# A change to a kernel

A Trainium2 kernel in raw Bass. Each change is traced through the code before it is run; then its result is given, and at the end why.

## The inputs

The reference program's inputs, by name, type and shape:

~~~text
dense_ctx: float32 [2048, 16]
ids: int32 [2048, 27]
tbl_0: float32 [1000, 128]
tbl_1: float32 [12500, 128]
tbl_2: float32 [125000, 128]
tbl_3: float32 [1250, 128]
tbl_4: float32 [1000, 128]
tbl_5: float32 [1250, 128]
tbl_6: float32 [1000, 128]
tbl_7: float32 [1250, 128]
tbl_8: float32 [1250, 128]
tbl_9: float32 [12500, 128]
tbl_10: float32 [12500, 128]
tbl_11: float32 [12500, 128]
tbl_12: float32 [1000, 128]
tbl_13: float32 [12500, 128]
tbl_14: float32 [1250, 128]
tbl_15: float32 [12500, 128]
tbl_16: float32 [12500, 128]
tbl_17: float32 [1000, 128]
tbl_18: float32 [1000, 128]
tbl_19: float32 [1250, 128]
tbl_20: float32 [12500, 128]
tbl_21: float32 [1250, 128]
tbl_22: float32 [1250, 128]
tbl_23: float32 [1250, 128]
tbl_24: float32 [1000, 128]
tbl_25: float32 [1250, 128]
tbl_26: float32 [1000, 128]
W_top1: float32 [367, 512]
b_top1: float32 [512]
W_top2: float32 [512, 256]
b_top2: float32 [256]
W_top3: float32 [256, 1]
~~~

## The kernel

This version passes the check below.

~~~python
import concourse.bass as bass
from concourse import mybir
F32 = mybir.dt.float32
BF16 = mybir.dt.bfloat16
F16 = mybir.dt.float16
I32 = mybir.dt.int32
ALU = mybir.AluOpType
ACT = mybir.ActivationFunctionType
P = 128
QUAD = 32
NF = 27
D = 128
BATCH = 2048
TILES = BATCH // P
PAIRS = TILES // 2
CTX = 16
H1, H2 = 512, 256
C1, C2 = H1 // P, H2 // P
SG = 4
RG = 8
ROUNDS = P // (SG * RG)
NJ = NF - 1
JS = 7
PICKED = (17, 18, 26, 24, 0, 12)
NPICK = len(PICKED)
GATHERED = [f for f in range(NF) if f not in PICKED]
VOCAB = 1000
VP = 125
VC = VOCAB // VP
PARTS = 3
NHOT = 3
TG = 4
GROUPS = [GATHERED[n:n + TG] for n in range(0, len(GATHERED), TG)]
NTG = len(GROUPS)
assert len(GROUPS[-1]) + 2 <= TG
FIRST_TILE = [("rows", 0), ("rows", 1), ("rows", 2), ("rows", 3), ("pick", 0), ("pick", 1),
              ("rows", 4), ("pick", 2), ("pick", 3), ("rows", 5), ("pick", 4), ("pick", 5)]
SECOND_TILE = [("rows", g) for g in range(NTG)]
HALF = (len(FIRST_TILE) + len(SECOND_TILE)) // 2
HALF_FIRST = len(FIRST_TILE) // 2
assert 2 * HALF == len(FIRST_TILE) + len(SECOND_TILE) and len(FIRST_TILE) % 2 == 0
def runs(features):
    out = []
    for k, f in enumerate(features):
        if out and out[-1][1] + out[-1][2] == f:
            out[-1] = (out[-1][0], out[-1][1], out[-1][2] + 1)
        else:
            out.append((k, f, 1))
    return out
def emb_count(i, h, kind, k):
    n = len(FIRST_TILE) + SECOND_TILE.index((kind, k)) if h else FIRST_TILE.index((kind, k))
    return 2 * HALF * i + n + 1
def build(nc, dense_ctx, ids, tables, W1, b1, W2, b2, W3, out):
    ids_tiles = ids.rearrange("(p t) f -> p t f", t=TILES)
    ctx_tiles = dense_ctx.rearrange("(p t) c -> p t c", t=TILES)
    ids_rows = nc.dram_tensor("ids_rows", (NPICK, BATCH), F16, kind="Internal").ap()
    from contextlib import ExitStack
    stack = ExitStack()
    with stack:
        def sb(name, shape, dt=F32):
            return stack.enter_context(nc.sbuf_tensor(name, shape, dt))
        def ps(name, shape):
            return stack.enter_context(nc.psum_tensor(name, shape, F32))
        def sem(name):
            return stack.enter_context(nc.semaphore(name))
        ids_sb = [sb(f"ids_{h}", [P, NF], I32) for h in range(2)]
        ctx_sb = sb("ctx_sb", [P, 2, CTX])
        rows = [sb(f"rows_{h}", [P, len(GATHERED), D]) for h in range(2)]
        embT = sb("embT", [P, 2 * P, QUAD])
        dots = sb("dots", [P, JS, 2 * P])
        w1_sb = sb("w1_sb", [P, JS, H1])
        w2_sb = sb("w2_sb", [P, C1, H2])
        w3_sb = sb("w3_sb", [P, C2])
        b1_sb = sb("b1_sb", [P, C1])
        b2_sb = sb("b2_sb", [P, C2])
        h1_sb = sb("h1_sb", [P, C1, 2 * P])
        h2_sb = sb("h2_sb", [P, C2, 2 * P])
        y_sb = sb("y_sb", [P, TILES])
        ident = sb("ident", [P, P])
        ids_all = sb("ids_all", [P, TILES, NF], I32)
        ids_f32 = sb("ids_f32", [P, NPICK, TILES])
        ids_f16 = sb("ids_f16", [NPICK * TILES, P], F16)
        ids_bc = sb("ids_bc", [P, NPICK, BATCH], F16)
        row_of_i32 = sb("row_of_i32", [P, VC], I32)
        row_of = sb("row_of", [P, VC])
        table_f32 = [sb(f"table_f32_{n}", [P, VC * D]) for n in range(2)]
        table_rest = sb("table_rest", [P, VC * D])
        parts = sb("parts", [P, NPICK, PARTS, VC * D], BF16)
        hot = sb("hot", [P, NHOT, VC, 2 * P], BF16)
        pE = [ps(f"pE_{n}", [P, TG, P]) for n in range(2)]
        pG = [ps(f"pG_{n}", [P, RG, P]) for n in range(2)]
        pM = [ps(f"pM_{n}", [P, 2, 2 * P]) for n in range(2)]
        pY = pM[0][:, 1, 0:2]
        pI = pM[0][:, 0, 0:P]
        w_loaded = sem("w_loaded")
        ids_all_loaded = sem("ids_all_loaded")
        ids_cast = sem("ids_cast")
        ids_turned = sem("ids_turned")
        ids_f16_made = sem("ids_f16_made")
        ids_rows_stored = sem("ids_rows_stored")
        ids_bc_loaded = sem("ids_bc_loaded")
        row_of_steps = sem("row_of_steps")
        table_loaded = [sem(f"table_loaded_{n}") for n in range(2)]
        part_v = sem("part_v")
        part_s = sem("part_s")
        w1_zeroed = sem("w1_zeroed")
        ident_steps = sem("ident_steps")
        zeroed = sem("zeroed")
        ids_loaded = [sem(f"ids_loaded_{h}") for h in range(2)]
        ctx_loaded = sem("ctx_loaded")
        arrived = [[sem(f"arrived_{h}_{g}") for g in range(NTG)] for h in range(2)]
        rows_free = sem("rows_free")
        tiles_begun = sem("tiles_begun")
        hot_made = sem("hot_made")
        emb_ready = sem("emb_ready")
        embT_v = sem("embT_v")
        embT_s = sem("embT_s")
        multiplied = sem("multiplied")
        dots_v = sem("dots_v")
        dots_s = sem("dots_s")
        h1_summed = sem("h1_summed")
        h1_v, h1_s = sem("h1_v"), sem("h1_s")
        h2_summed = sem("h2_summed")
        h2_v, h2_s = sem("h2_v"), sem("h2_s")
        y_summed = sem("y_summed")
        y_copied = sem("y_copied")
        stored = sem("stored")
        W_DMAS = (NF - 1) + 1 + 4
        block = stack.enter_context(nc.Block())
        @block.sync
        def _(sp):
            def load_ids(h, i):
                sp.dma_start(ids_sb[h][:, :], ids_tiles[:, 2 * i + h, :]).then_inc(ids_loaded[h], 16)
            def load_ctx(i):
                sp.dma_start(ctx_sb[:, :, :], ctx_tiles[:, bass.ds(2 * i, 2), :]).then_inc(ctx_loaded, 16)
            def load_table(k):
                sp.dma_start(table_f32[k % 2][0:VP, :], tables[PICKED[k]].rearrange("(p c) d -> p (c d)", c=VC))\
                  .then_inc(table_loaded[k % 2], 16)
            load_ids(0, 0)
            sp.dma_start(ids_all[:, :, :], ids_tiles).then_inc(ids_all_loaded, 16)
            load_table(0)
            load_table(1)
            load_ids(1, 0)
            load_ctx(0)
            sp.wait_ge(ids_f16_made, 1)
            sp.dma_start(ids_rows.rearrange("f (t p) -> (f t) p", p=P), ids_f16[:, :]).then_inc(ids_rows_stored, 16)
            sp.wait_ge(ids_rows_stored, 16)
            sp.dma_start(ids_bc[:, :, :], ids_rows.partition_broadcast(P)).then_inc(ids_bc_loaded, 16)
            for k in range(2, NPICK):
                sp.wait_ge(part_v, 2 * (k - 2) + 1)
                sp.wait_ge(part_s, 2 * (k - 2) + 1)
                load_table(k)
            sp.wait_ge(w1_zeroed, 1)
            for j in range(1, NF):
                r, s, first = j // JS, j % JS, j * (j - 1) // 2
                sp.dma_start(w1_sb[QUAD * r:QUAD * r + j, s, :], W1[first:first + j, :]).then_inc(w_loaded, 16)
            sp.dma_start(w1_sb[0:CTX, 0, :], W1[NF * (NF - 1) // 2:, :]).then_inc(w_loaded, 16)
            sp.dma_start(w2_sb[:, :, :], W2.rearrange("(c p) n -> p c n", p=P)).then_inc(w_loaded, 16)
            sp.dma_start(w3_sb[:, :], W3.rearrange("(c p) o -> p (c o)", p=P),
                         allow_slow_non_contiguous=True).then_inc(w_loaded, 16)
            sp.dma_start(b1_sb[:, :], b1.rearrange("(c p) -> p c", p=P),
                         allow_slow_non_contiguous=True).then_inc(w_loaded, 16)
            sp.dma_start(b2_sb[:, :], b2.rearrange("(c p) -> p c", p=P),
                         allow_slow_non_contiguous=True).then_inc(w_loaded, 16)
            with sp.Fori(1, PAIRS) as i:
                for h in range(2):
                    sp.wait_ge(emb_ready, emb_count(i - 1, h, "rows", NTG - 1))
                    load_ids(h, i)
                load_ctx(i)
            sp.wait_ge(y_copied, PAIRS + 1)
            sp.dma_start(out.rearrange("(p t) o -> p (t o)", t=TILES), y_sb[:, :]).then_inc(stored, 16)
            sp.wait_ge(stored, 16)
        @block.gpsimd
        def _(pool):
            def gather_pair(i, first):
                for h in range(2):
                    if not first:
                        pool.wait_ge(emb_ready, emb_count(i - 1, h, "rows", NTG - 1))
                        pool.sem_inc(rows_free, 1)
                    pool.wait_ge(ids_loaded[h], 16 * i + 16)
                    pool.sem_inc(tiles_begun, 1)
                    for g in range(NTG):
                        for k, f in enumerate(GROUPS[g]):
                            pool.indirect_dma_start(
                                rows[h][:, TG * g + k, :], None, tables[f],
                                bass.IndirectOffsetOnAxis(ids_sb[h][:, f:f + 1], 0),
                            ).then_inc(arrived[h][g], 16)
            pool.memset(ident[:, :], 0.0).then_inc(ident_steps, 1)
            pool.iota(row_of_i32[:, :], [[1, VC]], base=0, channel_multiplier=VC).then_inc(row_of_steps, 1)
            pool.wait_ge(ident_steps, 1)
            pool.affine_select(out=ident[:, :], in_=ident[:, :], compare_op=ALU.not_equal, fill=1.0,
                               base=0, pattern=[[-1, P]], channel_multiplier=1).then_inc(ident_steps, 1)
            gather_pair(0, True)
            with pool.Fori(1, PAIRS) as i:
                gather_pair(i, False)
        @block.tensor
        def _(pe):
            def bank_free(n, i, first):
                if n >= 2 or not first:
                    pe.wait_ge((embT_v, embT_s)[n % 2], HALF * i + n // 2)
            def transpose_group(h, g, n, i, first=False):
                pe.wait_ge(arrived[h][g], 16 * len(GROUPS[g]) * (i + 1))
                bank_free(n, i, first)
                for k in range(len(GROUPS[g])):
                    last = nc.tensor.transpose(pE[n % 2][:, k, :], rows[h][:, TG * g + k, :], ident[:, :])
                if g == NTG - 1 and h == 1:
                    pe.wait_ge(ctx_loaded, 16 * i + 16)
                    for k in range(2):
                        last = nc.tensor.transpose(pE[n % 2][0:CTX, TG - 2 + k, :], ctx_sb[:, k, :], ident[:, :])
                last.then_inc(emb_ready, 1)
            def pick(k, n, i, first=False):
                pe.wait_ge(hot_made, NPICK * i + k + 1)
                bank_free(n, i, first)
                for c in range(VC):
                    for part in range(PARTS):
                        last = nc.tensor.matmul(
                            pE[n % 2][:, 0:2, :].rearrange("p a b -> p (a b)"), parts[0:VP, k, part, D * c:D * c + D],
                            hot[0:VP, k % NHOT, c, :], start=(c + part == 0), stop=(c == VC - 1 and part == PARTS - 1))
                last.then_inc(emb_ready, 1)
            def multiply_round(h, k, i, first=False):
                if k == 0:
                    pe.wait_ge(embT_v, HALF * i + (HALF_FIRST, HALF)[h])
                    pe.wait_ge(embT_s, HALF * i + (HALF_FIRST, HALF)[h])
                if not (first and k < 2):
                    pe.wait_ge(dots_v, 2 * ROUNDS * i + ROUNDS * h + k - 1)
                    pe.wait_ge(dots_s, 2 * ROUNDS * i + ROUNDS * h + k - 1)
                for n in range(RG):
                    s = P * h + SG * (RG * k + n)
                    last = nc.tensor.matmul(
                        pG[k % 2][:, n, 0:SG * NJ],
                        embT[:, s:s + SG, :].rearrange("p s f -> p (s f)"),
                        embT[:, s:s + SG, 1:NF], start=True, stop=True)
                last.then_inc(multiplied, 1)
            def layer1(i):
                pe.wait_ge(dots_v, 2 * ROUNDS * (i + 1))
                pe.wait_ge(dots_s, 2 * ROUNDS * (i + 1))
                pe.wait_ge(y_copied, i + 1)
                for c in range(C1):
                    for s in range(JS):
                        last = nc.tensor.matmul(pM[c // 2][:, c % 2, :], w1_sb[:, s, P * c:P * c + P], dots[:, s, :],
                                                start=(s == 0), stop=(s == JS - 1))
                    if c % 2:
                        last.then_inc(h1_summed, 1)
            def layer2(i):
                pe.wait_ge(h1_s, 2 * i + 2)
                pe.wait_ge(h1_v, 2 * i + 2)
                for c in range(C2):
                    for k in range(C1):
                        last = nc.tensor.matmul(pM[c][:, 0, :], w2_sb[:, k, P * c:P * c + P], h1_sb[:, k, :],
                                                start=(k == 0), stop=(k == C1 - 1))
                    last.then_inc(h2_summed, 1)
            def layer3(i):
                pe.wait_ge(h2_s, i + 1)
                pe.wait_ge(h2_v, i + 1)
                for h in range(2):
                    for k in range(C2):
                        last = nc.tensor.matmul(pY[:, h:h + 1], h2_sb[:, k, P * h:P * h + P],
                                                w3_sb[:, k:k + 1], start=(k == 0), stop=(k == C2 - 1))
                last.then_inc(y_summed, 1)
            def first_tile(i, first):
                for n, (kind, k) in enumerate(FIRST_TILE):
                    if kind == "rows":
                        transpose_group(0, k, n, i, first)
                        if not first and k < ROUNDS:
                            multiply_round(1, k, i - 1)
                    else:
                        pick(k, n, i, first)
            def second_tile(i, first):
                for g in range(NTG):
                    transpose_group(1, g, len(FIRST_TILE) + g, i, first)
                    if g == 0 and not first:
                        layer1(i - 1)
                    if 1 <= g <= ROUNDS:
                        multiply_round(0, g - 1, i, first)
                    if g == 2 and not first:
                        layer2(i - 1)
                    if g == 3 and not first:
                        layer3(i - 1)
            pe.wait_ge(ident_steps, 2)
            pe.wait_ge(ids_cast, 1)
            nc.tensor.transpose(pI[0:NPICK * TILES, :], ids_f32[:, :, :].rearrange("p f t -> p (f t)"), ident[:, :])\
                .then_inc(ids_turned, 1)
            pe.wait_ge(part_v, 2 * NPICK)
            pe.wait_ge(part_s, 2 * NPICK)
            first_tile(0, True)
            pe.wait_ge(zeroed, 2)
            second_tile(0, True)
            pe.wait_ge(w_loaded, 16 * W_DMAS)
            with pe.Fori(1, PAIRS) as i:
                first_tile(i, False)
                second_tile(i, False)
            for g in range(ROUNDS):
                multiply_round(1, g, PAIRS - 1)
            layer1(PAIRS - 1)
            layer2(PAIRS - 1)
            layer3(PAIRS - 1)
        def copy_dots(copy, h, k, quadrants, done):
            for q in quadrants:
                for r in range(4):
                    j0, j1 = max(JS * r, 1), min(JS * r + JS, NF)
                    s0 = P * h + SG * RG * k + q
                    last = copy(
                        dots[QUAD * r:QUAD * r + QUAD, j0 - JS * r:j1 - JS * r, s0:s0 + SG * RG - SG + 1:SG]
                        .rearrange("p j n -> p n j"),
                        pG[k % 2][QUAD * q:QUAD * q + QUAD, :, NJ * q + j0 - 1:NJ * q + j1 - 1])
            last.then_inc(done, 1)
        def copy_embeddings(copy, bank, h, kind, k, done):
            if kind == "pick":
                f = PICKED[k]
                last = copy(embT[:, :, f], bank[:, 0:2, :].rearrange("p a b -> p (a b)"))
            else:
                if h == 1 and k == NTG - 1:
                    copy(dots[0:CTX, 0, :], bank[0:CTX, TG - 2:TG, :].rearrange("p a b -> p (a b)"))
                for at, f, count in runs(GROUPS[k]):
                    last = copy(embT[:, P * h:P * h + P, f:f + count].rearrange("p s f -> p f s"),
                                bank[:, at:at + count, :])
            last.then_inc(done, 1)
        @block.vector
        def _(dve):
            def copy_bank(h, n, kind, k, i):
                if n % 2 == 0:
                    dve.wait_ge(emb_ready, 2 * HALF * i + n + 1)
                    copy_embeddings(nc.vector.tensor_copy, pE[0], h, kind, k, embT_v)
            def make_hot(k, i, first):
                if k >= NHOT:
                    dve.wait_ge(emb_ready, emb_count(i, 0, "pick", k - NHOT))
                elif not first:
                    dve.wait_ge(emb_ready, emb_count(i - 1, 0, "pick", k + NHOT * ((NPICK - 1 - k) // NHOT)))
                for c in range(VC):
                    last = nc.vector.tensor_scalar(hot[0:VP, k % NHOT, c, :], ids_bc[0:VP, k, bass.ds(2 * P * i, 2 * P)],
                                                   row_of[0:VP, c:c + 1], None, ALU.is_equal)
                last.then_inc(hot_made, 1)
            def copy_round(h, k, i):
                dve.wait_ge(multiplied, 2 * ROUNDS * i + ROUNDS * h + k + 1)
                copy_dots(nc.vector.tensor_copy, h, k, (0, 1), dots_v)
            def relu1(i):
                dve.wait_ge(h1_summed, 2 * i + 2)
                for c in (2, 3):
                    nc.vector.tensor_scalar(h1_sb[:, c, :], pM[1][:, c % 2, :], b1_sb[:, c:c + 1], 0.0, ALU.add, ALU.max)\
                        .then_inc(h1_v, 1)
            def relu2(i):
                dve.wait_ge(h2_summed, C2 * i + 2)
                nc.vector.tensor_scalar(h2_sb[:, 1, :], pM[1][:, 0, :], b2_sb[:, 1:2], 0.0, ALU.add, ALU.max)\
                    .then_inc(h2_v, 1)
            def copy_y(i):
                dve.wait_ge(y_summed, i + 1)
                nc.vector.tensor_copy(y_sb[:, bass.ds(2 * i, 2)], pY).then_inc(y_copied, 1)
            def first_tile(i, first):
                if first:
                    make_hot(0, i, first)
                    make_hot(1, i, first)
                for n, (kind, k) in enumerate(FIRST_TILE):
                    if kind == "pick" and k + 2 < NPICK:
                        make_hot(k + 2, i, first)
                    copy_bank(0, n, kind, k, i)
                    if kind == "rows" and not first and k < ROUNDS:
                        copy_round(1, k, i - 1)
                        if k % 2:
                            make_hot(k // 2, i, first)
            def second_tile(i, first):
                for g in range(NTG):
                    copy_bank(1, len(FIRST_TILE) + g, "rows", g, i)
                    if g == 0 and not first:
                        relu1(i - 1)
                    if 1 <= g <= ROUNDS:
                        copy_round(0, g - 1, i)
                    if g == 2 and not first:
                        relu2(i - 1)
                    if g == 3 and not first:
                        copy_y(i - 1)
            dve.wait_ge(ids_all_loaded, 16)
            for k, f in enumerate(PICKED):
                last = nc.vector.tensor_copy(ids_f32[:, k, :], ids_all[:, :, f])
            last.then_inc(ids_cast, 1)
            dve.wait_ge(row_of_steps, 1)
            nc.vector.tensor_copy(row_of[:, :], row_of_i32[:, :]).then_inc(row_of_steps, 1)
            nc.vector.memset(w1_sb[:, :, :], 0.0).then_inc(w1_zeroed, 1)
            nc.vector.memset(embT[:, :, NF:QUAD], 0.0).then_inc(zeroed, 1)
            nc.vector.memset(dots[:, :, :], 0.0).then_inc(zeroed, 1)
            nc.vector.memset(y_sb[:, :], 0.0).then_inc(y_copied, 1)
            for k in range(NPICK):
                table = table_f32[k % 2][0:VP, :]
                if k:
                    dve.wait_ge(part_v, 2 * k)
                dve.wait_ge(part_s, 2 * k + 1)
                nc.vector.tensor_tensor(table_rest[0:VP, :], table, parts[0:VP, k, 0, :], ALU.subtract)\
                    .then_inc(part_v, 1)
                dve.wait_ge(part_s, 2 * k + 2)
                nc.vector.tensor_tensor(parts[0:VP, k, 2, :], table_rest[0:VP, :], parts[0:VP, k, 1, :], ALU.subtract)\
                    .then_inc(part_v, 1)
            dve.wait_ge(row_of_steps, 2)
            dve.wait_ge(ids_bc_loaded, 16)
            first_tile(0, True)
            second_tile(0, True)
            dve.wait_ge(w_loaded, 16 * W_DMAS)
            with dve.Fori(1, PAIRS) as i:
                first_tile(i, False)
                second_tile(i, False)
            for g in range(ROUNDS):
                copy_round(1, g, PAIRS - 1)
            relu1(PAIRS - 1)
            relu2(PAIRS - 1)
            copy_y(PAIRS - 1)
        @block.scalar
        def _(act):
            def copy_bank(h, n, kind, k, i):
                if n % 2 == 1:
                    act.wait_ge(emb_ready, 2 * HALF * i + n + 1)
                    copy_embeddings(nc.scalar.copy, pE[1], h, kind, k, embT_s)
            def copy_round(h, k, i):
                act.wait_ge(multiplied, 2 * ROUNDS * i + ROUNDS * h + k + 1)
                copy_dots(nc.scalar.copy, h, k, (2, 3), dots_s)
            def relu1(i):
                act.wait_ge(h1_summed, 2 * i + 1)
                for c in (0, 1):
                    nc.scalar.activation(h1_sb[:, c, :], pM[0][:, c, :], ACT.Relu, bias=b1_sb[:, c:c + 1]).then_inc(h1_s, 1)
            def relu2(i):
                act.wait_ge(h2_summed, C2 * i + 1)
                nc.scalar.activation(h2_sb[:, 0, :], pM[0][:, 0, :], ACT.Relu, bias=b2_sb[:, 0:1]).then_inc(h2_s, 1)
            def first_tile(i, first):
                for n, (kind, k) in enumerate(FIRST_TILE):
                    copy_bank(0, n, kind, k, i)
                    if kind == "rows" and not first and k < ROUNDS:
                        copy_round(1, k, i - 1)
            def second_tile(i, first):
                for g in range(NTG):
                    copy_bank(1, len(FIRST_TILE) + g, "rows", g, i)
                    if g == 0 and not first:
                        relu1(i - 1)
                    if 1 <= g <= ROUNDS:
                        copy_round(0, g - 1, i)
                    if g == 2 and not first:
                        relu2(i - 1)
            act.wait_ge(ids_turned, 1)
            nc.scalar.copy(ids_f16[:, :], pI[0:NPICK * TILES, :]).then_inc(ids_f16_made, 1)
            for k in range(NPICK):
                act.wait_ge(table_loaded[k % 2], 16 * (k // 2) + 16)
                nc.scalar.copy(parts[0:VP, k, 0, :], table_f32[k % 2][0:VP, :]).then_inc(part_s, 1)
                act.wait_ge(part_v, 2 * k + 1)
                nc.scalar.copy(parts[0:VP, k, 1, :], table_rest[0:VP, :]).then_inc(part_s, 1)
            act.wait_ge(zeroed, 2)
            first_tile(0, True)
            second_tile(0, True)
            act.wait_ge(w_loaded, 16 * W_DMAS)
            with act.Fori(1, PAIRS) as i:
                first_tile(i, False)
                second_tile(i, False)
            for g in range(ROUNDS):
                copy_round(1, g, PAIRS - 1)
            relu1(PAIRS - 1)
            relu2(PAIRS - 1)
_TABLES = [f"tbl_{f}" for f in range(NF)]
_INS = ["dense_ctx", "ids", *_TABLES, "W_top1", "b_top1", "W_top2", "b_top2", "W_top3"]
def kernel(**inputs):
    import numpy as _np
    import concourse.bacc as _bacc
    from concourse import mybir as _mybir
    from concourse.bass_utils import run_bass_kernel_spmd as _run
    nc = _bacc.Bacc("TRN2", target_bir_lowering=False, num_devices=1)
    arrays, aps = {}, {}
    for name in _INS:
        a = _np.ascontiguousarray(inputs[name])
        arrays[f"in_{name}_dram"] = a
        aps[name] = nc.dram_tensor(f"in_{name}_dram", a.shape, _mybir.dt.from_np(a.dtype), kind="ExternalInput").ap()
    out = nc.dram_tensor("out_0_dram", (BATCH, 1), _mybir.dt.float32, kind="ExternalOutput").ap()
    build(nc, aps["dense_ctx"], aps["ids"], [aps[t] for t in _TABLES], aps["W_top1"], aps["b_top1"],
          aps["W_top2"], aps["b_top2"], aps["W_top3"], out)
    r = _run(nc, [arrays], core_ids=[0])
    return r.results[0]["out_0_dram"]
~~~

## The check

Each version is built for the chip and then run in the instruction-level simulator with its race detector on. The run must end, and the outputs must be finite and agree with the reference within bounds. A version can fail by a data race, a semaphore race, a deadlock, NaN or inf, wrong values, a read of memory that it has not written, or a refusal by the build. The simulator fills memory that was never written with NaN and refuses most reads of bytes that still belong to an earlier tile.

## Change 1, to the kernel above

~~~diff
--- before.py
+++ after.py
@@ -1,7 +1,7 @@
 import concourse.bass as bass
 from concourse import mybir
 F32 = mybir.dt.float32
-BF16 = mybir.dt.bfloat16
+F32R = mybir.dt.float32r
 F16 = mybir.dt.float16
 I32 = mybir.dt.int32
 ALU = mybir.AluOpType
@@ -27,7 +27,7 @@
 VOCAB = 1000
 VP = 125
 VC = VOCAB // VP
-PARTS = 3
+PARTS = 2
 NHOT = 3
 TG = 4
 GROUPS = [GATHERED[n:n + TG] for n in range(0, len(GATHERED), TG)]
@@ -35,10 +35,13 @@
 assert len(GROUPS[-1]) + 2 <= TG
 FIRST_TILE = [("rows", 0), ("rows", 1), ("rows", 2), ("rows", 3), ("pick", 0), ("pick", 1),
               ("rows", 4), ("pick", 2), ("pick", 3), ("rows", 5), ("pick", 4), ("pick", 5)]
+FIRST_OF_ALL = [("pick", 0), ("rows", 0), ("pick", 1), ("rows", 1), ("pick", 2), ("rows", 2),
+                ("pick", 3), ("rows", 3), ("rows", 4), ("rows", 5), ("pick", 4), ("pick", 5)]
 SECOND_TILE = [("rows", g) for g in range(NTG)]
-HALF = (len(FIRST_TILE) + len(SECOND_TILE)) // 2
-HALF_FIRST = len(FIRST_TILE) // 2
-assert 2 * HALF == len(FIRST_TILE) + len(SECOND_TILE) and len(FIRST_TILE) % 2 == 0
+BANKS = len(FIRST_TILE) + len(SECOND_TILE)
+assert BANKS % 2 == 0
+assert all(FIRST_OF_ALL.index(x) <= FIRST_TILE.index(x)
+           for x in [("rows", NTG - 1)] + [("pick", k) for k in range(NPICK - NHOT, NPICK)])
 def runs(features):
     out = []
     for k, f in enumerate(features):
@@ -49,7 +52,7 @@
     return out
 def emb_count(i, h, kind, k):
     n = len(FIRST_TILE) + SECOND_TILE.index((kind, k)) if h else FIRST_TILE.index((kind, k))
-    return 2 * HALF * i + n + 1
+    return BANKS * i + n + 1
 def build(nc, dense_ctx, ids, tables, W1, b1, W2, b2, W3, out):
     ids_tiles = ids.rearrange("(p t) f -> p t f", t=TILES)
     ctx_tiles = dense_ctx.rearrange("(p t) c -> p t c", t=TILES)
@@ -84,9 +87,8 @@
         row_of_i32 = sb("row_of_i32", [P, VC], I32)
         row_of = sb("row_of", [P, VC])
         table_f32 = [sb(f"table_f32_{n}", [P, VC * D]) for n in range(2)]
-        table_rest = sb("table_rest", [P, VC * D])
-        parts = sb("parts", [P, NPICK, PARTS, VC * D], BF16)
-        hot = sb("hot", [P, NHOT, VC, 2 * P], BF16)
+        parts = sb("parts", [P, NPICK, PARTS, VC * D], F32R)
+        hot = sb("hot", [P, NHOT, VC, 2 * P], F32R)
         pE = [ps(f"pE_{n}", [P, TG, P]) for n in range(2)]
         pG = [ps(f"pG_{n}", [P, RG, P]) for n in range(2)]
         pM = [ps(f"pM_{n}", [P, 2, 2 * P]) for n in range(2)]
@@ -101,8 +103,8 @@
         ids_bc_loaded = sem("ids_bc_loaded")
         row_of_steps = sem("row_of_steps")
         table_loaded = [sem(f"table_loaded_{n}") for n in range(2)]
+        part_s = sem("part_s")
         part_v = sem("part_v")
-        part_s = sem("part_s")
         w1_zeroed = sem("w1_zeroed")
         ident_steps = sem("ident_steps")
         zeroed = sem("zeroed")
@@ -113,8 +115,7 @@
         tiles_begun = sem("tiles_begun")
         hot_made = sem("hot_made")
         emb_ready = sem("emb_ready")
-        embT_v = sem("embT_v")
-        embT_s = sem("embT_s")
+        emb_copied = sem("emb_copied")
         multiplied = sem("multiplied")
         dots_v = sem("dots_v")
         dots_s = sem("dots_s")
@@ -147,8 +148,7 @@
             sp.wait_ge(ids_rows_stored, 16)
             sp.dma_start(ids_bc[:, :, :], ids_rows.partition_broadcast(P)).then_inc(ids_bc_loaded, 16)
             for k in range(2, NPICK):
-                sp.wait_ge(part_v, 2 * (k - 2) + 1)
-                sp.wait_ge(part_s, 2 * (k - 2) + 1)
+                sp.wait_ge(part_v, k - 1)
                 load_table(k)
             sp.wait_ge(w1_zeroed, 1)
             for j in range(1, NF):
@@ -167,7 +167,7 @@
                     sp.wait_ge(emb_ready, emb_count(i - 1, h, "rows", NTG - 1))
                     load_ids(h, i)
                 load_ctx(i)
-            sp.wait_ge(y_copied, PAIRS + 1)
+            sp.wait_ge(y_copied, PAIRS + 2)
             sp.dma_start(out.rearrange("(p t) o -> p (t o)", t=TILES), y_sb[:, :]).then_inc(stored, 16)
             sp.wait_ge(stored, 16)
         @block.gpsimd
@@ -197,7 +197,7 @@
         def _(pe):
             def bank_free(n, i, first):
                 if n >= 2 or not first:
-                    pe.wait_ge((embT_v, embT_s)[n % 2], HALF * i + n // 2)
+                    pe.wait_ge(emb_copied, BANKS * i + n - 1)
             def transpose_group(h, g, n, i, first=False):
                 pe.wait_ge(arrived[h][g], 16 * len(GROUPS[g]) * (i + 1))
                 bank_free(n, i, first)
@@ -209,6 +209,8 @@
                         last = nc.tensor.transpose(pE[n % 2][0:CTX, TG - 2 + k, :], ctx_sb[:, k, :], ident[:, :])
                 last.then_inc(emb_ready, 1)
             def pick(k, n, i, first=False):
+                if first:
+                    pe.wait_ge(part_v, k + 1)
                 pe.wait_ge(hot_made, NPICK * i + k + 1)
                 bank_free(n, i, first)
                 for c in range(VC):
@@ -219,8 +221,7 @@
                 last.then_inc(emb_ready, 1)
             def multiply_round(h, k, i, first=False):
                 if k == 0:
-                    pe.wait_ge(embT_v, HALF * i + (HALF_FIRST, HALF)[h])
-                    pe.wait_ge(embT_s, HALF * i + (HALF_FIRST, HALF)[h])
+                    pe.wait_ge(emb_copied, BANKS * i + (len(FIRST_TILE), BANKS)[h])
                 if not (first and k < 2):
                     pe.wait_ge(dots_v, 2 * ROUNDS * i + ROUNDS * h + k - 1)
                     pe.wait_ge(dots_s, 2 * ROUNDS * i + ROUNDS * h + k - 1)
@@ -231,69 +232,75 @@
                         embT[:, s:s + SG, :].rearrange("p s f -> p (s f)"),
                         embT[:, s:s + SG, 1:NF], start=True, stop=True)
                 last.then_inc(multiplied, 1)
-            def layer1(i):
-                pe.wait_ge(dots_v, 2 * ROUNDS * (i + 1))
-                pe.wait_ge(dots_s, 2 * ROUNDS * (i + 1))
-                pe.wait_ge(y_copied, i + 1)
+            def layer1(n, rounds, at=0, size=2 * P):
+                pe.wait_ge(dots_v, rounds)
+                pe.wait_ge(dots_s, rounds)
+                pe.wait_ge(y_copied, n + 1)
                 for c in range(C1):
                     for s in range(JS):
-                        last = nc.tensor.matmul(pM[c // 2][:, c % 2, :], w1_sb[:, s, P * c:P * c + P], dots[:, s, :],
-                                                start=(s == 0), stop=(s == JS - 1))
+                        last = nc.tensor.matmul(pM[c // 2][:, c % 2, 0:size], w1_sb[:, s, P * c:P * c + P],
+                                                dots[:, s, at:at + size], start=(s == 0), stop=(s == JS - 1))
                     if c % 2:
                         last.then_inc(h1_summed, 1)
-            def layer2(i):
-                pe.wait_ge(h1_s, 2 * i + 2)
-                pe.wait_ge(h1_v, 2 * i + 2)
+            def layer2(n, size=2 * P):
+                pe.wait_ge(h1_s, 2 * n + 2)
+                pe.wait_ge(h1_v, 2 * n + 2)
                 for c in range(C2):
                     for k in range(C1):
-                        last = nc.tensor.matmul(pM[c][:, 0, :], w2_sb[:, k, P * c:P * c + P], h1_sb[:, k, :],
+                        last = nc.tensor.matmul(pM[c][:, 0, 0:size], w2_sb[:, k, P * c:P * c + P], h1_sb[:, k, 0:size],
                                                 start=(k == 0), stop=(k == C1 - 1))
                     last.then_inc(h2_summed, 1)
-            def layer3(i):
-                pe.wait_ge(h2_s, i + 1)
-                pe.wait_ge(h2_v, i + 1)
-                for h in range(2):
+            def layer3(n, size=2 * P):
+                pe.wait_ge(h2_s, n + 1)
+                pe.wait_ge(h2_v, n + 1)
+                for h in range(size // P):
                     for k in range(C2):
                         last = nc.tensor.matmul(pY[:, h:h + 1], h2_sb[:, k, P * h:P * h + P],
                                                 w3_sb[:, k:k + 1], start=(k == 0), stop=(k == C2 - 1))
                 last.then_inc(y_summed, 1)
             def first_tile(i, first):
-                for n, (kind, k) in enumerate(FIRST_TILE):
+                for n, (kind, k) in enumerate(FIRST_OF_ALL if first else FIRST_TILE):
                     if kind == "rows":
                         transpose_group(0, k, n, i, first)
                         if not first and k < ROUNDS:
                             multiply_round(1, k, i - 1)
                     else:
                         pick(k, n, i, first)
-            def second_tile(i, first):
+            def second_tile(i, first, last):
                 for g in range(NTG):
                     transpose_group(1, g, len(FIRST_TILE) + g, i, first)
                     if g == 0 and not first:
-                        layer1(i - 1)
+                        layer1(i - 1, 2 * ROUNDS * i)
                     if 1 <= g <= ROUNDS:
                         multiply_round(0, g - 1, i, first)
                     if g == 2 and not first:
                         layer2(i - 1)
                     if g == 3 and not first:
                         layer3(i - 1)
+                    if g == ROUNDS and last:
+                        layer1(i, 2 * ROUNDS * i + ROUNDS, 0, P)
             pe.wait_ge(ident_steps, 2)
             pe.wait_ge(ids_cast, 1)
             nc.tensor.transpose(pI[0:NPICK * TILES, :], ids_f32[:, :, :].rearrange("p f t -> p (f t)"), ident[:, :])\
                 .then_inc(ids_turned, 1)
-            pe.wait_ge(part_v, 2 * NPICK)
-            pe.wait_ge(part_s, 2 * NPICK)
             first_tile(0, True)
             pe.wait_ge(zeroed, 2)
-            second_tile(0, True)
+            second_tile(0, True, False)
             pe.wait_ge(w_loaded, 16 * W_DMAS)
-            with pe.Fori(1, PAIRS) as i:
+            with pe.Fori(1, PAIRS - 1) as i:
                 first_tile(i, False)
-                second_tile(i, False)
-            for g in range(ROUNDS):
-                multiply_round(1, g, PAIRS - 1)
-            layer1(PAIRS - 1)
-            layer2(PAIRS - 1)
-            layer3(PAIRS - 1)
+                second_tile(i, False, False)
+            first_tile(PAIRS - 1, False)
+            second_tile(PAIRS - 1, False, True)
+            multiply_round(1, 0, PAIRS - 1)
+            layer2(PAIRS - 1, P)
+            multiply_round(1, 1, PAIRS - 1)
+            layer3(PAIRS - 1, P)
+            multiply_round(1, 2, PAIRS - 1)
+            multiply_round(1, 3, PAIRS - 1)
+            layer1(PAIRS, 2 * ROUNDS * PAIRS, P, P)
+            layer2(PAIRS, P)
+            layer3(PAIRS, P)
         def copy_dots(copy, h, k, quadrants, done):
             for q in quadrants:
                 for r in range(4):
@@ -304,7 +311,7 @@
                         .rearrange("p j n -> p n j"),
                         pG[k % 2][QUAD * q:QUAD * q + QUAD, :, NJ * q + j0 - 1:NJ * q + j1 - 1])
             last.then_inc(done, 1)
-        def copy_embeddings(copy, bank, h, kind, k, done):
+        def copy_embeddings(copy, bank, h, kind, k):
             if kind == "pick":
                 f = PICKED[k]
                 last = copy(embT[:, :, f], bank[:, 0:2, :].rearrange("p a b -> p (a b)"))
@@ -314,13 +321,9 @@
                 for at, f, count in runs(GROUPS[k]):
                     last = copy(embT[:, P * h:P * h + P, f:f + count].rearrange("p s f -> p f s"),
                                 bank[:, at:at + count, :])
-            last.then_inc(done, 1)
+            last.then_inc(emb_copied, 1)
         @block.vector
         def _(dve):
-            def copy_bank(h, n, kind, k, i):
-                if n % 2 == 0:
-                    dve.wait_ge(emb_ready, 2 * HALF * i + n + 1)
-                    copy_embeddings(nc.vector.tensor_copy, pE[0], h, kind, k, embT_v)
             def make_hot(k, i, first):
                 if k >= NHOT:
                     dve.wait_ge(emb_ready, emb_count(i, 0, "pick", k - NHOT))
@@ -333,31 +336,97 @@
             def copy_round(h, k, i):
                 dve.wait_ge(multiplied, 2 * ROUNDS * i + ROUNDS * h + k + 1)
                 copy_dots(nc.vector.tensor_copy, h, k, (0, 1), dots_v)
-            def relu1(i):
-                dve.wait_ge(h1_summed, 2 * i + 2)
+            def relu1(n, size=2 * P):
+                dve.wait_ge(h1_summed, 2 * n + 2)
                 for c in (2, 3):
-                    nc.vector.tensor_scalar(h1_sb[:, c, :], pM[1][:, c % 2, :], b1_sb[:, c:c + 1], 0.0, ALU.add, ALU.max)\
-                        .then_inc(h1_v, 1)
-            def relu2(i):
-                dve.wait_ge(h2_summed, C2 * i + 2)
-                nc.vector.tensor_scalar(h2_sb[:, 1, :], pM[1][:, 0, :], b2_sb[:, 1:2], 0.0, ALU.add, ALU.max)\
-                    .then_inc(h2_v, 1)
-            def copy_y(i):
-                dve.wait_ge(y_summed, i + 1)
-                nc.vector.tensor_copy(y_sb[:, bass.ds(2 * i, 2)], pY).then_inc(y_copied, 1)
+                    nc.vector.tensor_scalar(h1_sb[:, c, 0:size], pM[1][:, c % 2, 0:size], b1_sb[:, c:c + 1], 0.0,
+                                            ALU.add, ALU.max).then_inc(h1_v, 1)
+            def relu2(n, size=2 * P):
+                dve.wait_ge(h2_summed, C2 * n + 2)
+                nc.vector.tensor_scalar(h2_sb[:, 1, 0:size], pM[1][:, 0, 0:size], b2_sb[:, 1:2], 0.0,
+                                        ALU.add, ALU.max).then_inc(h2_v, 1)
+            def copy_y(n, at, size=2):
+                dve.wait_ge(y_summed, n + 1)
+                nc.vector.tensor_copy(y_sb[:, bass.ds(at, size)], pY[:, 0:size]).then_inc(y_copied, 1)
+            def first_tile(i):
+                for r in range(ROUNDS):
+                    copy_round(1, r, i - 1)
+                    if r % 2:
+                        make_hot(r // 2, i, False)
+                for k in range(2, NPICK):
+                    make_hot(k, i, False)
+            def second_tile(i):
+                relu1(i - 1)
+                copy_round(0, 0, i)
+                copy_round(0, 1, i)
+                relu2(i - 1)
+                copy_round(0, 2, i)
+                copy_y(i - 1, 2 * (i - 1))
+                copy_round(0, 3, i)
+            dve.wait_ge(ids_all_loaded, 16)
+            for k, f in enumerate(PICKED):
+                last = nc.vector.tensor_copy(ids_f32[:, k, :], ids_all[:, :, f])
+            last.then_inc(ids_cast, 1)
+            dve.wait_ge(row_of_steps, 1)
+            nc.vector.tensor_copy(row_of[:, :], row_of_i32[:, :]).then_inc(row_of_steps, 1)
+            for k in range(NPICK):
+                dve.wait_ge(part_s, k + 1)
+                nc.vector.tensor_tensor(parts[0:VP, k, 1, :], table_f32[k % 2][0:VP, :], parts[0:VP, k, 0, :],
+                                        ALU.subtract).then_inc(part_v, 1)
+                if k == 0:
+                    dve.wait_ge(row_of_steps, 2)
+                    dve.wait_ge(ids_bc_loaded, 16)
+                if k < NHOT:
+                    make_hot(k, 0, True)
+            nc.vector.memset(embT[:, :, NF:QUAD], 0.0).then_inc(zeroed, 1)
+            make_hot(NHOT, 0, True)
+            nc.vector.memset(dots[:, :, :], 0.0).then_inc(zeroed, 1)
+            nc.vector.memset(w1_sb[:, :, :], 0.0).then_inc(w1_zeroed, 1)
+            for k in range(NHOT + 1, NPICK):
+                make_hot(k, 0, True)
+            nc.vector.memset(y_sb[:, :], 0.0).then_inc(y_copied, 1)
+            dve.wait_ge(zeroed, 2)
+            for r in range(ROUNDS):
+                copy_round(0, r, 0)
+            dve.wait_ge(w_loaded, 16 * W_DMAS)
+            with dve.Fori(1, PAIRS - 1) as i:
+                first_tile(i)
+                second_tile(i)
+            first_tile(PAIRS - 1)
+            second_tile(PAIRS - 1)
+            relu1(PAIRS - 1, P)
+            copy_round(1, 0, PAIRS - 1)
+            relu2(PAIRS - 1, P)
+            copy_round(1, 1, PAIRS - 1)
+            copy_y(PAIRS - 1, TILES - 2, 1)
+            copy_round(1, 2, PAIRS - 1)
+            copy_round(1, 3, PAIRS - 1)
+            relu1(PAIRS, P)
+            relu2(PAIRS, P)
+            copy_y(PAIRS, TILES - 1, 1)
+        @block.scalar
+        def _(act):
+            def copy_bank(h, n, kind, k, i):
+                act.wait_ge(emb_ready, BANKS * i + n + 1)
+                copy_embeddings(nc.scalar.copy, pE[n % 2], h, kind, k)
+            def copy_round(h, k, i):
+                act.wait_ge(multiplied, 2 * ROUNDS * i + ROUNDS * h + k + 1)
+                copy_dots(nc.scalar.copy, h, k, (2, 3), dots_s)
+            def relu1(n, size=2 * P):
+                act.wait_ge(h1_summed, 2 * n + 1)
+                for c in (0, 1):
+                    nc.scalar.activation(h1_sb[:, c, 0:size], pM[0][:, c, 0:size], ACT.Relu, bias=b1_sb[:, c:c + 1])\
+                        .then_inc(h1_s, 1)
+            def relu2(n, size=2 * P):
+                act.wait_ge(h2_summed, C2 * n + 1)
+                nc.scalar.activation(h2_sb[:, 0, 0:size], pM[0][:, 0, 0:size], ACT.Relu, bias=b2_sb[:, 0:1])\
+                    .then_inc(h2_s, 1)
             def first_tile(i, first):
-                if first:
-                    make_hot(0, i, first)
-                    make_hot(1, i, first)
-                for n, (kind, k) in enumerate(FIRST_TILE):
-                    if kind == "pick" and k + 2 < NPICK:
-                        make_hot(k + 2, i, first)
+                for n, (kind, k) in enumerate(FIRST_OF_ALL if first else FIRST_TILE):
                     copy_bank(0, n, kind, k, i)
                     if kind == "rows" and not first and k < ROUNDS:
                         copy_round(1, k, i - 1)
-                        if k % 2:
-                            make_hot(k // 2, i, first)
-            def second_tile(i, first):
+            def second_tile(i, first, last):
                 for g in range(NTG):
                     copy_bank(1, len(FIRST_TILE) + g, "rows", g, i)
                     if g == 0 and not first:
@@ -366,89 +435,28 @@
                         copy_round(0, g - 1, i)
                     if g == 2 and not first:
                         relu2(i - 1)
-                    if g == 3 and not first:
-                        copy_y(i - 1)
-            dve.wait_ge(ids_all_loaded, 16)
-            for k, f in enumerate(PICKED):
-                last = nc.vector.tensor_copy(ids_f32[:, k, :], ids_all[:, :, f])
-            last.then_inc(ids_cast, 1)
-            dve.wait_ge(row_of_steps, 1)
-            nc.vector.tensor_copy(row_of[:, :], row_of_i32[:, :]).then_inc(row_of_steps, 1)
-            nc.vector.memset(w1_sb[:, :, :], 0.0).then_inc(w1_zeroed, 1)
-            nc.vector.memset(embT[:, :, NF:QUAD], 0.0).then_inc(zeroed, 1)
-            nc.vector.memset(dots[:, :, :], 0.0).then_inc(zeroed, 1)
-            nc.vector.memset(y_sb[:, :], 0.0).then_inc(y_copied, 1)
-            for k in range(NPICK):
-                table = table_f32[k % 2][0:VP, :]
-                if k:
-                    dve.wait_ge(part_v, 2 * k)
-                dve.wait_ge(part_s, 2 * k + 1)
-                nc.vector.tensor_tensor(table_rest[0:VP, :], table, parts[0:VP, k, 0, :], ALU.subtract)\
-                    .then_inc(part_v, 1)
-                dve.wait_ge(part_s, 2 * k + 2)
-                nc.vector.tensor_tensor(parts[0:VP, k, 2, :], table_rest[0:VP, :], parts[0:VP, k, 1, :], ALU.subtract)\
-                    .then_inc(part_v, 1)
-            dve.wait_ge(row_of_steps, 2)
-            dve.wait_ge(ids_bc_loaded, 16)
-            first_tile(0, True)
-            second_tile(0, True)
-            dve.wait_ge(w_loaded, 16 * W_DMAS)
-            with dve.Fori(1, PAIRS) as i:
-                first_tile(i, False)
-                second_tile(i, False)
-            for g in range(ROUNDS):
-                copy_round(1, g, PAIRS - 1)
-            relu1(PAIRS - 1)
-            relu2(PAIRS - 1)
-            copy_y(PAIRS - 1)
-        @block.scalar
-        def _(act):
-            def copy_bank(h, n, kind, k, i):
-                if n % 2 == 1:
-                    act.wait_ge(emb_ready, 2 * HALF * i + n + 1)
-                    copy_embeddings(nc.scalar.copy, pE[1], h, kind, k, embT_s)
-            def copy_round(h, k, i):
-                act.wait_ge(multiplied, 2 * ROUNDS * i + ROUNDS * h + k + 1)
-                copy_dots(nc.scalar.copy, h, k, (2, 3), dots_s)
-            def relu1(i):
-                act.wait_ge(h1_summed, 2 * i + 1)
-                for c in (0, 1):
-                    nc.scalar.activation(h1_sb[:, c, :], pM[0][:, c, :], ACT.Relu, bias=b1_sb[:, c:c + 1]).then_inc(h1_s, 1)
-            def relu2(i):
-                act.wait_ge(h2_summed, C2 * i + 1)
-                nc.scalar.activation(h2_sb[:, 0, :], pM[0][:, 0, :], ACT.Relu, bias=b2_sb[:, 0:1]).then_inc(h2_s, 1)
-            def first_tile(i, first):
-                for n, (kind, k) in enumerate(FIRST_TILE):
-                    copy_bank(0, n, kind, k, i)
-                    if kind == "rows" and not first and k < ROUNDS:
-                        copy_round(1, k, i - 1)
-            def second_tile(i, first):
-                for g in range(NTG):
-                    copy_bank(1, len(FIRST_TILE) + g, "rows", g, i)
-                    if g == 0 and not first:
-                        relu1(i - 1)
-                    if 1 <= g <= ROUNDS:
-                        copy_round(0, g - 1, i)
-                    if g == 2 and not first:
-                        relu2(i - 1)
+                    if g == ROUNDS and last:
+                        relu1(i, P)
             act.wait_ge(ids_turned, 1)
             nc.scalar.copy(ids_f16[:, :], pI[0:NPICK * TILES, :]).then_inc(ids_f16_made, 1)
             for k in range(NPICK):
                 act.wait_ge(table_loaded[k % 2], 16 * (k // 2) + 16)
                 nc.scalar.copy(parts[0:VP, k, 0, :], table_f32[k % 2][0:VP, :]).then_inc(part_s, 1)
-                act.wait_ge(part_v, 2 * k + 1)
-                nc.scalar.copy(parts[0:VP, k, 1, :], table_rest[0:VP, :]).then_inc(part_s, 1)
             act.wait_ge(zeroed, 2)
             first_tile(0, True)
-            second_tile(0, True)
+            second_tile(0, True, False)
             act.wait_ge(w_loaded, 16 * W_DMAS)
-            with act.Fori(1, PAIRS) as i:
+            with act.Fori(1, PAIRS - 1) as i:
                 first_tile(i, False)
-                second_tile(i, False)
-            for g in range(ROUNDS):
-                copy_round(1, g, PAIRS - 1)
-            relu1(PAIRS - 1)
-            relu2(PAIRS - 1)
+                second_tile(i, False, False)
+            first_tile(PAIRS - 1, False)
+            second_tile(PAIRS - 1, False, True)
+            copy_round(1, 0, PAIRS - 1)
+            relu2(PAIRS - 1, P)
+            for r in range(1, ROUNDS):
+                copy_round(1, r, PAIRS - 1)
+            relu1(PAIRS, P)
+            relu2(PAIRS, P)
 _TABLES = [f"tbl_{f}" for f in range(NF)]
 _INS = ["dense_ctx", "ids", *_TABLES, "W_top1", "b_top1", "W_top2", "b_top2", "W_top3"]
 def kernel(**inputs):
~~~

### Trace

1. The diff in order.
- BF16 becomes F32R; PARTS goes 3 to 2.
- FIRST_OF_ALL is a new bank order for pair 0. BANKS replaces 2 * HALF.
- `table_rest` goes; `parts` and `hot` change dtype.
- `embT_v` and `embT_s` merge into `emb_copied`.
- SP waits change: table reload on `part_v`, final store on `PAIRS + 2`.
- PE: new `bank_free`; `pick` waits `part_v` on the first pair; layers take a count and a size; the last pair is peeled, with a split top MLP.
- VectorE: bank copies go; setup is reordered with `make_hot` interleaved.
- ScalarE: copies every bank; only the first part of each table is made there.

2. Constants. NF = 27 less 6 picks gives 21 gathered, so NTG = 6, the last group holding one feature. ROUNDS = 128 / 32 = 4, BANKS = 12 + 6 = 18, PAIRS = 8, NPICK = 6, NHOT = 3.

3. Does SBUF still fit? Per partition: `parts` 6·2·1024·4 = 49152, `hot` 3·8·256·4 = 24576, `embT` 32768, `ids_bc` 24576, `rows` 21504, `w1_sb` 14336, `table_f32` 8192, `dots` 7168, `w2_sb` and `h1_sb` 4096 each, `h2_sb` 2048, `ids_all` 1728, and about 1.7 KB of small ones. The sum is near 195.9 KB in thousands, about 191 KiB. The Trainium skill's SBUF page gives about 208 KiB usable, so it fits with more than 5 KiB over.

4. Are the F32R operands legal? `parts[...,0,:]` is written by `nc.scalar.copy`, `parts[...,1,:]` by `tensor_tensor`, `hot` by `tensor_scalar`, each into SBUF. Both matmul operands in `pick` are F32R, and the output is fp32 PSUM of 256 columns in one bank. Both parts are written before `part_v` reaches k + 1, and `pick` waits for that on pair 0. The Trainium skill names fp32r matmuls among those it measured; nothing printed refuses them.

5. Table slots. `load_table(k)` waits `part_v >= k - 1`. For k = 2 that is 1: the subtract of table 0, which itself waited for `part_s >= 1`. Both readers of slot 0 are finished, so the reload is ordered.

6. Bank reuse. Bank n waits `emb_copied >= 18i + n - 1`. For n = 2, i = 0 it needs 1, the copy of bank 0. For n = 0, i = 1 it needs 17, the copy of bank 16. The counts suit one in-order copier. What matters now is when that copier starts.

7. ScalarE start. Its stream is: copy `ids_f16`; six part copies; `act.wait_ge(zeroed, 2)`; then `first_tile(0, True)`. No increment of `emb_copied` comes before that wait, since only `copy_embeddings` increments it. So who supplies `zeroed` = 2?

8. VectorE start. In order: ids cast, `row_of`, then per k the subtract, with `make_hot(0..2, 0, True)` after k = 0, 1, 2. With `first` true and k < NHOT these have no wait. After k = 5: `memset(embT[:, :, NF:QUAD], 0.0).then_inc(zeroed, 1)` gives `zeroed` = 1. Next is `make_hot(NHOT, 0, True)`, and only after it `memset(dots[:, :, :], 0.0).then_inc(zeroed, 1)`.

9. What does `make_hot(3, 0, True)` wait for? k >= NHOT, so `dve.wait_ge(emb_ready, emb_count(i, 0, "pick", k - NHOT))`, that is `emb_count(0, 0, "pick", 0)`. The function still indexes FIRST_TILE, where `("pick", 0)` stands at index 4. The result is 0 + 4 + 1 = 5. In FIRST_OF_ALL pick 0 is bank 0, so 1 would have been its count; the wait asks for five banks.

10. Can PE reach `emb_ready` = 5 meanwhile? `first_tile(0, True)` walks FIRST_OF_ALL.
- n = 0, pick 0: needs `part_v` 1 and `hot_made` 1; no bank wait. `emb_ready` = 1.
- n = 1, rows 0: needs its gathers; no bank wait. `emb_ready` = 2.
- n = 2, pick 1: `bank_free(2, 0, True)` gives `pe.wait_ge(emb_copied, 1)`.

`emb_copied` is 0 until ScalarE passes `zeroed >= 2`. ScalarE needs the `dots` memset, which sits behind the VectorE wait for `emb_ready >= 5`. PE is held at 2. Each of the three waits on the next, and no other engine increments any of these semaphores. The cycle closes on every schedule.

11. Does anything before it stop things? VectorE waits `ids_bc_loaded` after k = 0; that chain runs `ids_cast`, PE turn, ScalarE cast, SP store and load, none of which needs later VectorE work. SP loads tables 2 to 5 as `part_v` rises. The six subtracts complete, so the engines do arrive at the cycle. SP then stalls on `w1_zeroed`, also behind it.

12. The remaining places, briefly. `y_copied` reaches 1 + 7 + 2 = 10 = PAIRS + 2. In the last pair `layer1(i, 2 * ROUNDS * i + ROUNDS, 0, P)` is issued at g = 4, while context goes into `dots[0:CTX, 0, :]` only with group 5 of that second tile. `copy_dots` never writes that block, since j0 is 1 for r = 0. So layer 1 would read pair 6's context for the first half of pair 7. The overwrite is ordered after it, through `emb_ready` following on PE, so this is no race but a stale value, and wrong outputs for tile 14. The run would have to get that far.

13. Weighing. The certain and first fault is the start-up cycle: VectorE at `emb_ready >= 5`, PE at `emb_copied >= 1`, ScalarE at `zeroed >= 2`. The stale context would come only in the last pair. A build refusal over F32R is the remaining alternative and has no support in the lines. The forecast is that the run stops in a deadlock during pair 0.

Verdict before the run: it deadlocks (chance of passing: 3 in 100).

### Result

The version deadlocked.

~~~text
DeadlockException: Deadlock detected!
simulate(): machine quiescent with 49 timeline(s) still parked — deadlock:
  core 0 I-1546: parked on SemWait { wait: SyncWait { sync_type: semaphore, id: 133, ant_name: Some("emb_ready"), wait_mode: sem_ge_imm, wait_value: Some(5), wait_reg: None }, receive_overhead_ns: 7 }
  core 0 I-2035: parked on SemWait { wait: SyncWait { sync_type: semaphore, id: 114, ant_name: Some("zeroed"), wait_mode: sem_ge_imm, wait_value: Some(2), wait_reg: None }, receive_overhead_ns: 4 }
  core 0 I-291: parked on SemWait { wait: SyncWait { sync_type: semaphore, id: 133, ant_name: Some("emb_ready"), wait_mode: sem_ge_reg, wait_value: None, wait_reg: Some("Pool_tmp_288") }, receive_overhead_ns: 8 }
[cut]
~~~

## Trying a fix

Steps 7 to 10 found it: I-1546's emb_ready 5 is VectorE in make_hot(3), blocking the second zeroed increment that I-2035 awaits at 2. The dots memset must come first. Step 12's stale context needs layer 1 after group 5, behind emb_copied 144.

~~~diff
--- before.py
+++ after.py
@@ -278,5 +278,6 @@
                     if g == 3 and not first:
                         layer3(i - 1)
-                    if g == ROUNDS and last:
+                    if g == NTG - 1 and last:
+                        pe.wait_ge(emb_copied, BANKS * (i + 1))
                         layer1(i, 2 * ROUNDS * i + ROUNDS, 0, P)
             pe.wait_ge(ident_steps, 2)
@@ -380,6 +381,6 @@
                     make_hot(k, 0, True)
             nc.vector.memset(embT[:, :, NF:QUAD], 0.0).then_inc(zeroed, 1)
+            nc.vector.memset(dots[:, :, :], 0.0).then_inc(zeroed, 1)
             make_hot(NHOT, 0, True)
-            nc.vector.memset(dots[:, :, :], 0.0).then_inc(zeroed, 1)
             nc.vector.memset(w1_sb[:, :, :], 0.0).then_inc(w1_zeroed, 1)
             for k in range(NHOT + 1, NPICK):
@@ -436,5 +437,5 @@
                     if g == 2 and not first:
                         relu2(i - 1)
-                    if g == ROUNDS and last:
+                    if g == NTG - 1 and last:
                         relu1(i, P)
             act.wait_ge(ids_turned, 1)
~~~

Both memsets now precede the emb_ready wait, so ScalarE starts and banks 0 to 4 need only hot_made 3. The later waits, 6 and 8, are also reachable. In the last pair ScalarE copies bank 17 before relu1, so emb_copied reaches 144 and layer 1 reads pair 7's context. No space is added. The remaining risk is the accuracy of two F32R parts, or a race that the deadlock hid. Chance of passing: 85 in 100.

The patched version passed the check.

The run confirms that the patched order of waits ends and passes; it was not run on a chip. The patch cures the cycle. The count from `FIRST_TILE` stays: pair 0 waits for 5, 6 and 8 where `FIRST_OF_ALL` would need 1, 3 and 5. `emb_count` is another place to mend. In the last pair, layer 1 for the first half now waits for the copy of group 5. No run tested the context hunks alone.

## Why change 1 failed

The rule comes from the code: an engine may not wait, ahead of its own increment, for a count that needs that increment. In the kernel before the change both memsets precede every `emb_ready` wait on VectorE, so ScalarE and PE could always start.

The last pair has a second rule, also from the code: a matmul over `dots` must follow every copy that fills the block it reads, and `dots_v` and `dots_s` do not count the context copy. Before the change each `layer1` came after its pair's group 5 and after `multiply_round(1, 0, i)`, which waited for all bank copies of that pair. A chip executing the failing version's waits would hang too (not run).

The trace in hindsight. Steps 9 and 10 decided it: the count taken from the old order, against a PE that stops at 2. The message names no engine for the waits for `emb_ready` 5 and `zeroed` 2; the code assigns them to VectorE and ScalarE. PE's wait is not among the printed lines of the message and follows from the code. The space sum recounts to 195,896 bytes, and `y_copied` to 10.

The first run settles that the build accepts the F32R operands, which step 4 left on the absence of a refusal; the patched version's pass adds that two F32R parts stay within the bounds. Step 12's second fault was never reached in the failing version. The patched version mends it together with the first.

To carry over. When a change gives one iteration its own issue order, recompute every wait whose count is derived from the old order. Then check whether an increment that another engine needs now sits behind such a wait.
